# A change to a kernel

A Trainium2 kernel in raw Bass. Each change is traced through the code before it is run; then its result is given, and at the end why.

## The inputs

From the reference program:

~~~python
kernel_name = 'mk_prb_d1_jaxref_r4_513f70'
~~~

The reference program's inputs, by name, type and shape:

~~~text
L0_attn_x: float32 [1, 2048, 512]
L0_attn_slope_rate: float32 [16, 1, 1]
L0_attn_W_qkvu: float32 [2048, 512]
L0_attn_W_out: float32 [512, 512]
L0_ffn_w_router: float32 [512]
L0_ffn_wq: float32 [512, 2048]
L0_ffn_bq: float32 [2048]
L0_ffn_wk: float32 [512, 1024]
L0_ffn_bk: float32 [1024]
L0_ffn_wv: float32 [512, 1024]
L0_ffn_bv: float32 [1024]
L0_ffn_wo: float32 [2048, 512]
L0_ffn_w_gate: float32 [512, 2048]
L0_ffn_w_up: float32 [512, 2048]
L0_ffn_w_down: float32 [2048, 512]
L0_ffn_ln1_w: float32 [512]
L0_ffn_ln2_w: float32 [512]
~~~

## The kernel

This version passes the check below. Parts that the changes do not touch are left out, as marked.

~~~python
import concourse.bass as bass
from concourse import mybir
from contextlib import ExitStack
P = 128
N_TOK, DM = 2048, 512
NH, DH = 16, 32
NK = DM // P
GROUP = 256
G = N_TOK // GROUP
CH = GROUP // P
N_TILES = N_TOK // P
SEL = N_TOK // 8
NS = SEL // P
FH, FKV, FD = 16, 8, 128
NPROJ = 8
PER_SLOT = NPROJ // CH
XT_AHEAD = 4
LN_AHEAD = 5
NX = 3
NBASE = 6
def build(nc, x, WT, WoT, s_hid, s_row, s_head, w_router, wq, bq, wk, bk, wv, bv, wo, w_gate, w_up,
          w_down, ln1, ln2, rope, scores, out):
    f32, f32r, bf16, i32 = mybir.dt.float32, mybir.dt.float32r, mybir.dt.bfloat16, mybir.dt.int32
    ALU, ACT = mybir.AluOpType, mybir.ActivationFunctionType
    V, S, T, Q = nc.vector, nc.scalar, nc.tensor, nc.gpsimd
# ... lines 26 to 31 left out
    with ctx:
        def sb(name, shape, dt=f32, c=ctx):
            return c.enter_context(nc.sbuf_tensor(name, shape, dt))
# ... lines 35 to 39 left out
        XX = sb("XX", [P, 2 * NX, DM])
        small = sb("small", [P, 200])
        taken = [0]
        def col(n):
            taken[0] += n
            assert taken[0] <= 200
            return small[:, taken[0] - n:taken[0]]
# ... lines 47 to 50 left out
        score_all, n_ge, n_gt, n_eq, rank, chosen, place, before = (col(N_TILES) for _ in range(8))
        stats = sb("stats", [P, NX, 6])
        mv = sb("mv", [P, NX, 2])
# ... lines 54 to 64 left out
        KT, QT, UT = (sb(n, [P, 2, NK, GROUP], f32, ca) for n in ("KT", "QT", "UT"))
        VT = sb("VT", [P, 2, CH, DM], f32, ca)
        BASE = sb("BASE", [P, NBASE, DM], f32, ca)
# ... lines 68 to 72 left out
        DEC = sb("DEC", [P, NH, P], f32, ca)
        QD = sb("QD", [P, NK, P], f32, ca)
        KD = sb("KD", [P, DM], f32, ca)
        A = sb("A", [P, NH, P], f32, ca)
        state, state_dec, kv_new = (sb(n, [P, NK, P], f32, ca) for n in ("state", "state_dec", "kv_new"))
        BM = sb("BM", [P, P], f32, ca)
# ... lines 79 to 82 left out
        X, XN = XX[:, 0:NX, :], XX[:, NX:, :]
# ... lines 84 to 101 left out
        CS = sb("CS", [P, 2, SEL], f32, cb)
# ... lines 103 to 110 left out
        ao = sb("ao", [P, NS, DM], f32, cb)
# ... lines 112 to 114 left out
        SM, PR = (sb(n, [P, 2, 3 * P], f32, cb) for n in ("SM", "PR"))
        PN = sb("PN", [P, 2, 3 * P], f32, cb)
# ... lines 117 to 119 left out
        cb.close()
        hs, xsn, xs = XX[:, 0:NS, :], XX[:, NS:2 * NS, :], XX[:, 2 * NS:, :]
        top, ntop, psum_, pinv = (fsmall[:, 4 * n:4 * n + 4].rearrange("p (a b) -> p a b", a=2) for n in range(4))
        sel_score, gate, sumsq, sd_s, r_s = (fsmall[:, 16 + 2 * n:18 + 2 * n] for n in range(5))
        def wide(w):
            return lambda i: w.rearrange("(k p) n -> p k n", p=P)[:, :, i * DM:(i + 1) * DM]
        def tall(w):
            return lambda i: w.rearrange("(h p) n -> p h n", p=P)[:, 4 * i:4 * i + 4, :]
# ... lines 128 to 134 left out
        PT_AT, PV_AT, WO_AT = 2, 3, 4
        STEPS = FH + WO_AT
        units_of_step = {1: (10,), 2: (11,), 3: (12,), 5: (13,), 7: (14,), 9: (15,)}
        def kq_unit(h):
            return 9 + h // 2 if h >= 4 else 6
        def kq_count(u):
            return sum(units[n][0][0] != "V" for n in range(u + 1))
# ... lines 142 to 145 left out
        B = [ctx.enter_context(nc.psum_tensor(f"bank{i}", [P, 512], f32)) for i in range(8)]
        def score_bank(N, half, b):
            return B[2 + b] if half and N >= N_TILES - CH else B[b]
        def xt_bank(M):
            return B[6] if M == 1 else B[5]
        def tiles4(ap):
            return ap.rearrange("p (k m) -> p k m", k=4)
        def sems(names):
            return [ctx.enter_context(nc.semaphore(n)) for n in names.split()]
        class Chain:
            def __init__(self, eng, done):
                self.eng, self.done, self.n = eng, done, 0
            def link(self, ins):
                self.n += 1
                ins.then_inc(self.done, 1)
                self.eng.wait_ge(self.done, self.n)
        x_in = sems("x_in_0 x_in_1 x_in_2")
        const_in, sbc_in, score_out = sems("const_in sbc_in score_out")
        w_raw = sems("w_raw_k w_raw_q w_raw_v w_raw_u w_raw_o")
        stored = sems("stored_even stored_odd")
        raw_in = sems("raw_in_even raw_in_odd")
        part_in, picked, scattered = sems("part_in picked scattered")
        consts, slopes_ok, iota_ok, masks_ok, tok_ok, lag_ok = sems("consts slopes_ok iota_ok masks_ok tok_ok lag_ok")
        decays_ok, dec_ok, bm_ok, causal_ok = sems("decays_ok dec_ok bm_ok causal_ok")
        w_hi, w_lo, w_lo_pool = sems("w_hi w_lo w_lo_pool")
        var_ok, sd_ln_ok, xn_ok, score_ok, base_ok = sems("var_ok sd_ln_ok xn_ok score_ok base_ok")
        xt_ps, xt_hi, xt_lo, proj_ps, proj_sb = sems("xt_ps xt_hi xt_lo proj_ps proj_sb")
        k_hi, q_hi, k_lo, q_lo, q_dec, kt_ps, k_dec = sems("k_hi q_hi k_lo q_lo q_dec kt_ps k_dec")
        s_ps, masked, inter_ps, kv_ps, kv_masked, pv_ps = sems("s_ps masked inter_ps kv_ps kv_masked pv_ps")
        state_dk, state_ok, uo_ok, sq_ok, uo_hi, uo_lo = sems("state_dk state_ok uo_ok sq_ok uo_hi uo_lo")
        rms_ps, sd_o_ok, out_ps, final_ok = sems("rms_ps sd_o_ok out_ps final_ok")
        compared, tied, counted = sems("compared tied counted")
        rank_ok, cnt_ps, oh_ok, idx_ps, idx_ok = sems("rank_ok cnt_ps oh_ok idx_ps idx_ok")
        dve_chain, pool_chain = sems("dve_chain pool_chain")
        fw_hi, fw_lo = sems("fw_hi fw_lo")
        var_s_ok, sd_s_ok, hs_ok, ht_ps, tab_ps = sems("var_s_ok sd_s_ok hs_ok ht_ps tab_ps")
        cs_ok, ht_hi, ht_lo = sems("cs_ok ht_hi ht_lo")
        unit_ps, unit_b, staged_ok, unit_hi, unit_lo = sems("unit_ps unit_b staged_ok unit_hi unit_lo")
        sc_ps, sm_ok, exp_ok, pn_ok, pt_ps, pt_hi, pt_lo = sems("sc_ps sm_ok exp_ok pn_ok pt_ps pt_hi pt_lo")
        ot_ps, ot_hi, ot_lo, wo_ps, gate_ok = sems("ot_ps ot_hi ot_lo wo_ps gate_ok")
        g_ps, u_ps, sg_ok, mt_ok, mt_hi, mt_lo = sems("g_ps u_ps sg_ok mt_ok mt_hi mt_lo")
        down_ps, delta_ok = sems("down_ps delta_ok")
        def last_use(b):
            if b < 0:
                return unit_ps, 0
            k, i = order[b][0], int(order[b][1])
            if k in "KVQ":
                return unit_ps, [u for u, (name, _) in enumerate(units) if name == order[b]][-1] + 1
            return {"O": (wo_ps, 4 * i + 4), "G": (g_ps, 2 * i + 2), "U": (u_ps, 2 * i + 2),
                    "D": (down_ps, i + 1)}[k]
        def proj_tiles(N):
            group = N // CH + 1
            return [NPROJ * group + PER_SLOT * (N % CH) + i for i in range(PER_SLOT)] if group < G else []
        slots_of_chunks = range(-CH, N_TILES)
        block = ctx.enter_context(nc.Block())
        @block.sync
        def _(sp):
            def load_x(M):
                if M >= NX:
                    sp.wait_ge(base_ok, M - NX + 1)
                sp.dma_start(X[:, M % NX, :], x_t[M]).then_inc(x_in[M % NX], 16)
            def load_block(b):
                k = order[b]
                if b >= 2:
                    sp.wait_ge(fw_hi, b - 1), sp.wait_ge(fw_lo, b - 1)
                sp.dma_start(raw[b % 2][:], source[k[0]](int(k[1]))).then_inc(raw_in[b % 2], 16)
            def store(N):
                sp.wait_ge(final_ok, N + 1)
                sp.dma_start(out_t[N], BASE[:, N % NBASE, :]).then_inc(stored[N % 2], 16)
# ... lines 215 to 225 left out
            for N in slots_of_chunks:
                M = N + LN_AHEAD
# ... lines 228 to 240 left out
                if N == N_TILES - CH:
# ... lines 242 to 244 left out
                    sp.wait_ge(counted, N_TILES)
                    sp.dma_start(bqk[:, 0:FKV], bk).then_inc(part_in, 16)
                    sp.dma_start(bqk[:, FKV:], bq).then_inc(part_in, 16)
                    sp.dma_start(ln12[:, 0, :], ln1).then_inc(part_in, 16)
                    sp.dma_start(ln12[:, 1, :], ln2).then_inc(part_in, 16)
                    sp.dma_start(bvb[:], bv.partition_broadcast(P)).then_inc(part_in, 16)
                    load_block(2)
            store(N_TILES - 2)
# ... lines 253 to 259 left out
        def _(act):
            def weights_hi(n):
                act.wait_ge(w_raw[n], 16)
                q = (1, 0, 2, 3, 0)[n]
                dst, src = (Wh[:, :, q * DM:(q + 1) * DM], raw_qkvu[n]) if n < 4 else (Woh[:], raw_wo)
                S.activation(dst, src, ACT.Copy).then_inc(w_hi, 1)
            def ln_sd(first, count):
                act.wait_ge(var_ok, first + count), act.wait_ge(consts, 1)
                s = first % NX
                S.activation(sd_ln[:, s:s + count], mv[:, s:s + count, 1], ACT.Sqrt, bias=eps_ln)\
                    .then_inc(sd_ln_ok, count)
            def xt_high(M):
                act.wait_ge(xt_ps, M + 1)
                act.wait_ge(proj_ps, NPROJ * max(M // CH - 1, 0))
                bank = xt_bank(M)
                S.activation(xTh[:, M // CH % 2, :, M % CH * P:(M % CH + 1) * P], tiles4(bank[:]), ACT.Copy)\
                    .then_inc(xt_hi, 1)
            def evacuate(tile):
# ... lines 278 to 293 left out
                else:
                    dst = {"K": KT, "Q": QT, "U": UT}[name][:, g % 2, 2 * j:2 * j + 2, :].rearrange("p k m -> p (k m)")
                S.activation(dst, B[2 + tile % 2][:], ACT.Silu if name in "KQ" else ACT.Copy).then_inc(proj_sb, 1)
            def k_high(N):
                act.wait_ge(proj_sb, NPROJ * (N // CH) + 2)
                act.wait_ge(s_ps, 2 * N), act.wait_ge(k_lo, N)
                cols = slice(N % CH * P, (N % CH + 1) * P)
                S.activation(kh[:], KT[:, N // CH % 2, :, cols], ACT.Copy).then_inc(k_hi, 1)
            def q_high(N, half):
                act.wait_ge(proj_sb, NPROJ * (N // CH) + 4), act.wait_ge(bm_ok, 1)
                act.wait_ge(s_ps, 2 * N + half), act.wait_ge(q_lo, 2 * N + half)
                cols = slice(N % CH * P, (N % CH + 1) * P)
                for r in range(4):
                    rows = slice(DH * r, DH * r + DH)
                    ins = S.activation(QBh[rows, :, r, :], QT[rows, N // CH % 2, 2 * half:2 * half + 2, cols], ACT.Copy)
                ins.then_inc(q_hi, 1)
            def count_marks(tiles):
                for n in tiles:
                    act.wait_ge(compared, n + 1)
                    S.activation(above_me[n % 2], above_me[n % 2], ACT.Copy, accum_out=n_ge[:, n:n + 1])\
                        .then_inc(counted, 1)
            def rms_sd(N):
                act.wait_ge(rms_ps, N + 1)
                act.wait_ge(final_ok, N)
                S.activation(sd_o, B[7][:, 0:1], ACT.Sqrt, scale=1.0 / DM, bias=eps_rms).then_inc(sd_o_ok, 1)
            def decay_tables(part):
                act.wait_ge(iota_ok, 3), act.wait_ge(lag_ok, 1), act.wait_ge(slopes_ok, 1)
                for h in range(part * NH // 2, (part + 1) * NH // 2):
                    S.activation(DEC[:, h, :], lag, ACT.Exp, scale=nshead[:, h:h + 1])
                if part:
                    for k in range(NK):
                        S.activation(QD[:, k, :], ahead, ACT.Exp, scale=nshid[:, k:k + 1])
                    S.activation(bdec, shid, ACT.Exp, scale=-float(P))
                    S.activation(KD[:], KD[:], ACT.Exp, scale=age).then_inc(decays_ok, 1)
            def block_hi(b):
                act.wait_ge(raw_in[b % 2], 16 * (b // 2 + 1))
                act.wait_ge(*last_use(b - 3))
                S.activation(whi[b % 3][:], raw[b % 2][:], ACT.Copy).then_inc(fw_hi, 1)
            act.wait_ge(consts, 1)
            S.activation(sd_ln[:, NX - 1:NX], eps_ln, ACT.Sqrt)
# ... lines 334 to 339 left out
            for N in slots_of_chunks:
                tiles = proj_tiles(N)
                M = N + LN_AHEAD
# ... lines 343 to 369 left out
                    weights_hi(3)
                if N + XT_AHEAD < N_TILES and N != -1:
                    xt_high(N + XT_AHEAD)
                if tiles and N != -1:
                    evacuate(tiles[2])
                if N == -2:
                    weights_hi(4)
                count_marks(rank_in.get((N, 2), ()))
                if N >= N_TILES - CH:
                    block_hi(N - (N_TILES - CH))
                if N >= 0:
                    act.wait_ge(uo_ok, N + 1)
                    act.wait_ge(rms_ps, N)
                    S.activation(sq[:], tiles4(B[4][:]), ACT.Square).then_inc(sq_ok, 1)
                    act.wait_ge(out_ps, N), act.wait_ge(uo_lo, N)
                    S.activation(uoh[:], uo[:], ACT.Copy).then_inc(uo_hi, 1)
                if tiles:
                    evacuate(tiles[3])
            def norm_sd(n, func_input, scale, bias):
                S.activation(sd_s, func_input, ACT.Sqrt, scale=scale, bias=bias).then_inc(sd_s_ok, 1)
            def hidden_high(n):
                act.wait_ge(ht_ps, n + 1), act.wait_ge(part_in, 16 * 5)
                if n:
                    act.wait_ge(unit_ps, len(units))
                else:
                    act.wait_ge(kt_ps, N_TILES - 1), act.wait_ge(k_lo, N_TILES)
                    act.wait_ge(q_lo, 2 * N_TILES)
                for k in range(NK):
                    ins = S.activation(HTh[:, k, :], B[k // 2][:, (k % 2) * SEL:(k % 2 + 1) * SEL], ACT.Copy,
                                       scale=ln12[:, n, k:k + 1])
                    if k % 2:
                        ins.then_inc(ht_hi, 1)
            def unit_bias(u):
                k, p = units[u]
                if k[0] == "V":
                    return
                act.wait_ge(unit_ps, u + 1)
                if u >= 2:
                    act.wait_ge(staged_ok, u - 1)
                for i in range(2):
                    head = 4 * int(k[1]) + 2 * p + i + (FKV if k[0] == "Q" else 0)
                    ins = S.activation(qb[:, u % 2, i, :], B[u % 2][:, i * SEL:(i + 1) * SEL], ACT.Identity,
                                       bias=bqk[:, head:head + 1])
                ins.then_inc(unit_b, 1)
            def unit_dst(u, part):
                k, p = units[u]
                i = int(k[1])
                if k[0] == "V":
                    return (Vh, Vl)[part][:, p, i * DM:(i + 1) * DM]
                dst = ((KRh, KRl) if k[0] == "K" else (QRh, QRl))[part]
                return dst[:, 4 * i + 2 * p:4 * i + 2 * p + 2, :].rearrange("p h m -> p (h m)")
            def unit_high(u):
                act.wait_ge(staged_ok, u + 1)
                S.activation(unit_dst(u, 0), staged[:, u % 2, :], ACT.Copy).then_inc(unit_hi, 1)
            act.wait_ge(var_s_ok, 1)
            norm_sd(0, mv[:, 0:NS, 1], 1.0, eps_ln)
            rms_sd(N_TILES - 1)
            act.wait_ge(var_s_ok, 2)
            norm_sd(1, sumsq, 1.0 / DM, eps_rms)
            hidden_high(0)
            block_hi(2)
            for u in range(before_heads):
                unit_bias(u)
                if u:
                    unit_high(u - 1)
                if u % 2:
                    block_hi(u // 2 + 3)
            unit_high(before_heads - 1)
            S.activation(gate, sel_score, ACT.Exp, scale=-1.0).then_inc(gate_ok, 1)
            for h in range(STEPS):
                for u in units_of_step.get(h - 1, ()):
                    unit_high(u)
                if h < FH:
                    act.wait_ge(sm_ok, h + 1)
                    if h >= 2:
                        act.wait_ge(pn_ok, h - 1)
                    for t, cols in ((0, slice(0, P)), (1, slice(P, 3 * P))):
                        ins = S.activation(PR[:, h % 2, cols], SM[:, h % 2, cols], ACT.Exp, scale=float(FD) ** -0.5,
                                           bias=ntop[:, h % 2, t:t + 1], accum_out=psum_[:, h % 2, t:t + 1])
                    ins.then_inc(exp_ok, 1)
                p, g = h - PT_AT, h - PV_AT
                if 0 <= p < FH:
                    act.wait_ge(pt_ps, p + 1)
                    if p >= 2:
                        act.wait_ge(ot_ps, p - 1)
                    S.activation(PTh[:, p % 2, :], B[4][:, 0:3 * P], ACT.Copy).then_inc(pt_hi, 1)
                if 0 <= g < FH:
                    act.wait_ge(ot_ps, g + 1)
                    if g >= 2:
                        act.wait_ge(wo_ps, g - 1)
                    S.activation(OTh[:, g % 2, :], B[5][:, 0:SEL], ACT.Copy).then_inc(ot_hi, 1)
                for u in units_of_step.get(h, ()):
                    unit_bias(u)
                if h in split_after:
                    block_hi(block_of[split_after[h]])
            block_hi(14)
            act.wait_ge(var_s_ok, 3)
            norm_sd(2, sumsq, 1.0 / DM, eps_rms)
            hidden_high(1)
            for j in range(4):
                for p in range(2):
                    m = 2 * j + p
                    act.wait_ge(g_ps, m + 1)
                    if m >= 2:
                        act.wait_ge(mt_ok, m - 1)
                    S.activation(sg[:, m % 2, :], B[m % 2][:], ACT.Silu).then_inc(sg_ok, 1)
                block_hi(block_of[f"G{j}"] + 3) if block_of[f"G{j}"] + 3 < len(order) else None
                for p in range(2):
                    m = 2 * j + p
                    act.wait_ge(mt_ok, m + 1)
                    S.activation(QRh[:, 2 * m:2 * m + 2, :].rearrange("p h m -> p (h m)"), staged[:, m % 2, :],
                                 ACT.Copy).then_inc(mt_hi, 1)
                for b in range(block_of[f"G{j}"] + 4, (block_of[f"G{j + 1}"] if j < 3 else len(order)) + 3):
                    if b < len(order):
                        block_hi(b)
        @block.vector
        def _(dve):
            ch = Chain(dve, dve_chain)
            V.memset(eps_ln, 1e-5)
            V.memset(ones1, 1.0)
            V.memset(eps_rms, 1e-6).then_inc(consts, 1)
            def ln_stats(M):
                s = M % NX
                dve.wait_ge(x_in[s], 16 * (M // NX + 1))
                dve.wait_ge(xn_ok, max(M - NX + 1, 0))
                ch.link(V.bn_stats(stats[:, s, :], X[:, s, :]))
                V.bn_aggr(mv[:, s, :], stats[:, s, :]).then_inc(var_ok, 1)
            def ln_norm(M):
                s = M % NX
                dve.wait_ge(sd_ln_ok, M + 1)
                ch.link(V.reciprocal(rstd[:, s:s + 1], sd_ln[:, s:s + 1]))
                if M >= NX:
                    dve.wait_ge(xt_ps, M - NX + 1), dve.wait_ge(base_ok, M - NX + 1)
                V.tensor_scalar(XN[:, s, :], X[:, s, :], mv[:, s, 0:1], rstd[:, s:s + 1], ALU.subtract,
                                ALU.mult).then_inc(xn_ok, 1)
            def router(M):
                dve.wait_ge(const_in, 64), dve.wait_ge(xn_ok, M + 1)
                V.tensor_tensor_reduce(out=kv_new[:].rearrange("p k m -> p (k m)"), in0=XN[:, M % NX, :], in1=wr_b[:],
                                       scale=1.0, scalar=0.0, op0=ALU.mult, op1=ALU.add,
                                       accum_out=score_all[:, M:M + 1]).then_inc(score_ok, 1)
            def xt_low(M):
                at = slice(M % CH * P, (M % CH + 1) * P)
                dve.wait_ge(xt_hi, M + 1)
                V.tensor_tensor(xTl[:, M // CH % 2, :, at], tiles4(xt_bank(M)[:]), xTh[:, M // CH % 2, :, at].bitcast(f32),
                                ALU.subtract).then_inc(xt_lo, 1)
            def weights_lo(n):
                dve.wait_ge(w_hi, n + 1)
                q = (1, 0, 2, 3, 0)[n]
                dst, hi, src = (Wl[:, :, q * DM:(q + 1) * DM], Wh[:, :, q * DM:(q + 1) * DM], raw_qkvu[n]) \
                    if n < 4 else (Wol[:], Woh[:], raw_wo)
                V.tensor_tensor(dst, src, hi.bitcast(f32), ALU.subtract).then_inc(w_lo, 1)
            def compare(tiles):
                for n in tiles:
# ... lines 523 to 532 left out
                    V.scalar_tensor_tensor(out=ties[:, n * P:(n + 1) * P], in0=s_bc[:, n * P:(n + 1) * P], scalar=me,
                                           in1=below[:], op0=ALU.is_equal, op1=ALU.mult,
                                           accum_out=n_eq[:, n:n + 1]).then_inc(tied, 1)
            def choose_tokens():
                dve.wait_ge(counted, N_TILES), dve.wait_ge(tied, N_TILES)
                ch.link(V.tensor_tensor(rank, n_ge, n_eq, ALU.add))
                V.tensor_scalar(chosen, rank, float(SEL), None, ALU.is_lt)
                V.tensor_scalar(chosen_b[:], rank, float(SEL), None, ALU.is_lt).then_inc(rank_ok, 1)
            def place_tokens():
                dve.wait_ge(cnt_ps, 1), dve.wait_ge(rank_ok, 1)
                ch.link(V.tensor_copy(n_gt, B[5][:, N_TILES:2 * N_TILES]))
                ch.link(V.tensor_tensor_scan(before, n_gt, n_ge, 0.0, ALU.add, ALU.bypass))
                ch.link(V.tensor_tensor(before, before, n_gt, ALU.subtract))
                ch.link(V.tensor_tensor(place, B[5][:, 0:N_TILES], before, ALU.add))
                ch.link(V.tensor_scalar(n_eq, chosen, -float(N_TOK), float(N_TOK), ALU.mult, ALU.add))
                ch.link(V.tensor_tensor(place, place, n_eq, ALU.add))
                for n in range(N_TILES):
                    ins = V.tensor_scalar(one_hot[:, n, :], slots[:], place[:, n:n + 1], None, ALU.is_equal)
                ins.then_inc(oh_ok, 1)
            def token_indices():
                dve.wait_ge(idx_ps, 1)
                ch.link(V.tensor_copy(idx_f[:], B[5][:, 0:2 * NS]))
                for t in range(NS):
                    ins = V.scalar_tensor_tensor(out=idx[:, t:t + 1], in0=idx_f[:, 2 * t + 1:2 * t + 2],
                                                 scalar=float(P), in1=idx_f[:, 2 * t:2 * t + 1], op0=ALU.mult,
                                                 op1=ALU.add)
                ins.then_inc(idx_ok, 1)
            def q_low(N, half):
                dve.wait_ge(q_hi, 2 * N + half + 1), dve.wait_ge(s_ps, 2 * N + half)
                cols = slice(N % CH * P, (N % CH + 1) * P)
                for r in range(4):
                    rows = slice(DH * r, DH * r + DH)
                    ins = V.tensor_tensor(QBl[rows, :, r, :], QT[rows, N // CH % 2, 2 * half:2 * half + 2, cols],
                                          QBh[rows, :, r, :].bitcast(f32), ALU.subtract)
                ins.then_inc(q_lo, 1)
            def mask(N, half):
                dve.wait_ge(s_ps, 2 * N + half + 1), dve.wait_ge(pv_ps, N), dve.wait_ge(dec_ok, 1)
                for b in range(2):
                    heads = slice(8 * half + 4 * b, 8 * half + 4 * b + 4)
                    V.tensor_tensor(A[:, heads, :], tiles4(score_bank(N, half, b)[:]), DEC[:, heads, :], ALU.mult)\
                        .then_inc(masked, 1)
            def state_part(N):
                dve.wait_ge(kv_ps, N + 1), dve.wait_ge(bm_ok, 1)
                dve.wait_ge(score_ok, min(N + LN_AHEAD + 1, N_TILES)), dve.wait_ge(state_ok, N)
                V.tensor_tensor(kv_new[:], tiles4(B[6][:]), BM[:].unsqueeze(1).to_broadcast([P, NK, P]), ALU.mult)\
                    .then_inc(kv_masked, 1)
            def final(N):
                dve.wait_ge(out_ps, N + 1), dve.wait_ge(sd_o_ok, N + 1)
                ch.link(V.reciprocal(r_o, sd_o))
                dve.wait_ge(base_ok, N + 1)
                V.scalar_tensor_tensor(out=BASE[:, N % NBASE, :], in0=B[7][:], scalar=r_o, in1=BASE[:, N % NBASE, :],
                                       op0=ALU.mult, op1=ALU.add).then_inc(final_ok, 1)
            for M in range(CH):
                ln_stats(M)
# ... lines 587 to 595 left out
            V.tensor_scalar(nshead, shead, -1.0, None, ALU.mult)
            V.tensor_scalar(nshid, shid, -1.0, None, ALU.mult).then_inc(slopes_ok, 1)
            dve.wait_ge(iota_ok, 3)
            V.tensor_scalar(lag, lag, 0.0, None, ALU.max).then_inc(lag_ok, 1)
# ... lines 600 to 609 left out
            for N in slots_of_chunks:
                M = N + LN_AHEAD
# ... lines 612 to 619 left out
                if 0 <= N < N_TILES - 1:
                    dve.wait_ge(kt_ps, N + 1), dve.wait_ge(kv_ps, N)
                    V.tensor_tensor(kdec[:], B[5][:], KD[:], ALU.mult).then_inc(k_dec, 1)
                if 0 <= N < N_TILES - 1:
                    q_low(N, 1)
# ... lines 625 to 648 left out
                if N == -1:
                    dve.wait_ge(decays_ok, 1), dve.wait_ge(masks_ok, 3)
                    V.tensor_tensor(DEC[:], DEC[:], tri[:].unsqueeze(1).to_broadcast([P, NH, P]), ALU.mult)\
                        .then_inc(dec_ok, 1)
                compare(rank_in.get((N, 2), ()))
                if N >= 0:
                    at = slice(N % CH * P, (N % CH + 1) * P)
                    dve.wait_ge(pv_ps, N + 1), dve.wait_ge(uo_hi, N), dve.wait_ge(uo_lo, N)
                    V.tensor_tensor(uo[:], tiles4(B[4][:]), UT[:, N // CH % 2, :, at], ALU.mult).then_inc(uo_ok, 1)
            dve.wait_ge(picked, 16 * 2 * NS)
            def normed(n, src):
                for t in range(NS):
                    ins = V.tensor_tensor_reduce(out=hs[:, t, :], in0=src[:, t, :], in1=src[:, t, :], scale=1.0,
                                                 scalar=0.0, op0=ALU.mult, op1=ALU.add, accum_out=sumsq[:, t:t + 1])
                ins.then_inc(var_s_ok, 1)
                dve.wait_ge(sd_s_ok, n + 2)
                ch.link(V.reciprocal(r_s, sd_s))
                for t in range(NS):
                    ins = V.tensor_scalar(hs[:, t, :], src[:, t, :], r_s[:, t:t + 1], None, ALU.mult)
                ins.then_inc(hs_ok, 1)
            def hidden_low(n):
                for k in range(NK):
                    dve.wait_ge(ht_hi, NK // 2 * n + k // 2 + 1)
                    V.scalar_tensor_tensor(out=HTl[:, k, :], in0=B[k // 2][:, (k % 2) * SEL:(k % 2 + 1) * SEL],
                                           scalar=ln12[:, n, k:k + 1], in1=HTh[:, k, :].bitcast(f32), op0=ALU.mult,
                                           op1=ALU.subtract).then_inc(ht_lo, 1)
            def low_of(dst, src, high, done):
                V.tensor_tensor(dst, src, high.bitcast(f32), ALU.subtract).then_inc(done, 1)
            for t in range(NS):
                ch.link(V.bn_stats(stats[:, t, :], xs[:, t, :]))
            for t in range(NS):
                ins = V.bn_aggr(mv[:, t, :], stats[:, t, :])
            ins.then_inc(var_s_ok, 1)
            dve.wait_ge(sd_s_ok, 1)
            ch.link(V.reciprocal(r_s, sd_s))
            for t in range(NS):
                ch.link(V.tensor_scalar(xsn[:, t, :], xs[:, t, :], mv[:, t, 0:1], r_s[:, t:t + 1], ALU.subtract,
                                        ALU.mult))
            normed(0, xsn)
            final(N_TILES - 1)
            hidden_low(0)
            dve.wait_ge(final_ok, N_TILES), dve.wait_ge(stored[0], 8 * N_TILES), dve.wait_ge(stored[1], 8 * N_TILES)
            for t in range(NS):
                ch.link(V.tensor_tensor_reduce(out=ao[:, t, :], in0=xsn[:, t, :], in1=wr_b[:], scale=1.0, scalar=0.0,
                                               op0=ALU.mult, op1=ALU.add, accum_out=sel_score[:, t:t + 1]))
            dve.wait_ge(tab_ps, 1)
            V.tensor_copy(CS[:].rearrange("p a m -> p (a m)"), B[2][:]).then_inc(cs_ok, 1)
            def stage(u):
                k, p = units[u]
                if u >= 2:
                    dve.wait_ge(unit_hi, u - 1), dve.wait_ge(unit_lo, u - 1)
                if k[0] == "V":
                    dve.wait_ge(unit_ps, u + 1), dve.wait_ge(part_in, 16 * 5)
                    i = int(k[1])
                    V.tensor_tensor(staged[:, u % 2, :], B[u % 2][:], bvb[:, i * DM:(i + 1) * DM], ALU.add)\
                        .then_inc(staged_ok, 1)
                    return
                dve.wait_ge(unit_b, kq_count(u)), dve.wait_ge(cs_ok, 1)
                dve.wait_ge(staged_ok, u)
                both = qb[:, u % 2]
                half = P // 2
                V.tensor_tensor(rope1[:], both, CS[:, 0, :].unsqueeze(1).to_broadcast([P, 2, SEL]), ALU.mult)
                for a, b in ((0, half), (half, 0)):
                    ins = V.tensor_tensor(rope2[a:a + half], both[b:b + half],
                                          CS[b:b + half, 1, :].unsqueeze(1).to_broadcast([half, 2, SEL]), ALU.mult)
                ch.link(ins)
                V.tensor_tensor(staged[:, u % 2, :].rearrange("p (a m) -> p a m", a=2), rope1[:], rope2[:],
                                ALU.add).then_inc(staged_ok, 1)
            def unit_low(u):
                k, p = units[u]
                i = int(k[1])
                dve.wait_ge(unit_hi, u + 1)
                if k[0] == "V":
                    low_of(Vl[:, p, i * DM:(i + 1) * DM], staged[:, u % 2, :], Vh[:, p, i * DM:(i + 1) * DM], unit_lo)
                else:
                    hi, lo = (KRh, KRl) if k[0] == "K" else (QRh, QRl)
                    heads = slice(4 * i + 2 * p, 4 * i + 2 * p + 2)
                    low_of(lo[:, heads, :], staged[:, u % 2, :].rearrange("p (a m) -> p a m", a=2), hi[:, heads, :],
                           unit_lo)
# ... lines 728 to 733 left out
            for h in range(STEPS):
                if h < FH:
                    dve.wait_ge(sc_ps, h + 1)
                    if h >= 2:
                        dve.wait_ge(exp_ok, h - 1)
                    for t, cols in ((0, slice(0, P)), (1, slice(P, 3 * P))):
                        ins = V.tensor_tensor_reduce(out=SM[:, h % 2, cols], in0=B[2 + h % 2][:, cols], in1=causal[:, cols],
                                                     scale=1.0, scalar=-3.0e38, op0=ALU.add, op1=ALU.max,
                                                     accum_out=top[:, h % 2, t:t + 1])
                    ch.link(ins)
                    V.tensor_scalar(ntop[:, h % 2, :], top[:, h % 2, :], -(float(FD) ** -0.5), None, ALU.mult)\
                        .then_inc(sm_ok, 1)
                for u in units_of_step.get(h - 1, ()):
                    unit_low(u)
                n = h - 1
                if 0 <= n < FH:
                    dve.wait_ge(exp_ok, n + 1)
                    if n >= 2:
                        dve.wait_ge(pt_ps, n - 1)
                    ch.link(V.reciprocal(pinv[:, n % 2, :], psum_[:, n % 2, :]))
                    for t, cols in ((0, slice(0, P)), (1, slice(P, 3 * P))):
                        ins = V.tensor_scalar(PN[:, n % 2, cols], PR[:, n % 2, cols], pinv[:, n % 2, t:t + 1], None,
                                              ALU.mult)
                    ins.then_inc(pn_ok, 1)
                p, g = h - PT_AT, h - PV_AT
                if 0 <= p < FH:
                    dve.wait_ge(pt_hi, p + 1)
                    if p >= 2:
                        dve.wait_ge(ot_ps, p - 1)
                    low_of(PTl[:, p % 2, :], B[4][:, 0:3 * P], PTh[:, p % 2, :], pt_lo)
                if 0 <= g < FH:
                    dve.wait_ge(ot_hi, g + 1)
                    if g >= 2:
                        dve.wait_ge(wo_ps, g - 1)
                    low_of(OTl[:, g % 2, :], B[5][:, 0:SEL], OTh[:, g % 2, :], ot_lo)
                for u in units_of_step.get(h, ()):
                    stage(u)
            dve.wait_ge(gate_ok, 1)
            ch.link(V.tensor_scalar(gate, gate, 1.0, None, ALU.add))
            ch.link(V.reciprocal(gate, gate))
            dve.wait_ge(wo_ps, FH)
            for t in range(NS):
                ins = V.tensor_copy(ao[:, t, :], B[6 + t][:])
            ch.link(ins)
            for t in range(NS):
                ins = V.tensor_tensor(xs[:, t, :], xsn[:, t, :], ao[:, t, :], ALU.add)
            ch.link(ins)
            normed(1, xs)
            hidden_low(1)
            for j in range(4):
                for p in range(2):
                    m = 2 * j + p
                    dve.wait_ge(sg_ok, m + 1), dve.wait_ge(u_ps, m + 1)
                    if m >= 2:
                        dve.wait_ge(mt_hi, m - 1), dve.wait_ge(mt_lo, m - 1)
                    V.tensor_tensor(staged[:, m % 2, :], sg[:, m % 2, :], B[2 + m % 2][:], ALU.mult)\
                        .then_inc(mt_ok, 1)
                for p in range(2):
                    m = 2 * j + p
                    dve.wait_ge(mt_hi, m + 1)
                    low_of(QRl[:, 2 * m:2 * m + 2, :], staged[:, m % 2, :].rearrange("p (a m) -> p a m", a=2),
                           QRh[:, 2 * m:2 * m + 2, :], mt_lo)
            dve.wait_ge(down_ps, 4)
            for t in range(NS):
                ins = V.tensor_tensor(ao[:, t, :], B[6 + t][:], ao[:, t, :], ALU.add)
            ch.link(ins)
            for t in range(NS):
                V.tensor_scalar(hs[:, t, :], ao[:, t, :], gate[:, t:t + 1], None, ALU.mult).then_inc(delta_ok, 1)
        @block.gpsimd
        def _(pool):
            Q.iota(lag, pattern=[[1, P]], base=0, channel_multiplier=-1, allow_small_or_imprecise_dtypes=True)\
                .then_inc(iota_ok, 1)
            Q.iota(ahead, pattern=[[1, P]], base=1, channel_multiplier=0, allow_small_or_imprecise_dtypes=True)\
                .then_inc(iota_ok, 1)
            Q.iota(age, pattern=[[0, 1]], base=1 - P, channel_multiplier=1, allow_small_or_imprecise_dtypes=True)\
                .then_inc(iota_ok, 1)
            Q.memset(ident[:], 0.0).then_inc(pool_chain, 1)
            Q.memset(tri[:], 1.0).then_inc(pool_chain, 1)
            Q.memset(below[:], 1.0).then_inc(pool_chain, 1)
            Q.memset(above[:], 1.0).then_inc(pool_chain, 1)
            Q.memset(ones_sq[:], 1.0)
            pool.wait_ge(pool_chain, 4)
            Q.affine_select(out=ident[:], in_=ident[:], compare_op=ALU.not_equal, fill=1.0, base=0,
                            pattern=[[-1, P]], channel_multiplier=1).then_inc(masks_ok, 1)
# ... lines 818 to 828 left out
            def base(M):
                pool.wait_ge(xn_ok, M + 1)
                if M >= NBASE:
                    pool.wait_ge(stored[M % 2], 16 * ((M - NBASE) // 2 + 1))
                elif M == NBASE - 1:
                    pool.wait_ge(decays_ok, 1)
                Q.tensor_tensor(BASE[:, M % NBASE, :], X[:, M % NX, :], XN[:, M % NX, :], ALU.add)\
                    .then_inc(base_ok, 1)
            def weights_lo(n):
                pool.wait_ge(w_hi, n + 1)
                Q.tensor_tensor(Wl[:, :, n * DM:(n + 1) * DM], raw_qkvu[n], Wh[:, :, n * DM:(n + 1) * DM].bitcast(f32),
                                ALU.subtract).then_inc(w_lo_pool, 1)
            def q_decayed(N):
                pool.wait_ge(inter_ps, N), pool.wait_ge(decays_ok, 1), pool.wait_ge(proj_sb, NPROJ * (N // CH) + 4)
                Q.tensor_tensor(qdec[:], QT[:, N // CH % 2, :, N % CH * P:(N % CH + 1) * P], QD[:], ALU.mult)\
                    .then_inc(q_dec, 1)
            def state_decayed(N):
                pool.wait_ge(state_ok, N), pool.wait_ge(bm_ok, 1)
                Q.tensor_tensor(state_dec[:], state[:], bdec.unsqueeze(2).to_broadcast([P, NK, P]), ALU.mult)\
                    .then_inc(state_dk, 1)
            def new_state(N):
                pool.wait_ge(kv_masked, N + 1), pool.wait_ge(state_dk, N + 1)
                Q.tensor_tensor(state[:], kv_new[:], state_dec[:], ALU.add).then_inc(state_ok, 1)
            def k_low(N):
                pool.wait_ge(k_hi, N + 1)
                Q.tensor_tensor(kl[:], KT[:, N // CH % 2, :, N % CH * P:(N % CH + 1) * P], kh[:].bitcast(f32),
                                ALU.subtract).then_inc(k_lo, 1)
            def uo_low(N):
                pool.wait_ge(uo_hi, N + 1), pool.wait_ge(out_ps, N)
                Q.tensor_tensor(uol[:], uo[:], uoh[:].bitcast(f32), ALU.subtract).then_inc(uo_lo, 1)
            def gather():
                pool.wait_ge(idx_ok, 1)
                for t in range(NS):
                    for dst, src in ((xs[:, t, :], x), (tab[:, t * 2 * FD:(t + 1) * 2 * FD], rope)):
                        Q.indirect_dma_start(out=dst, out_offset=None, in_=src,
                                             in_offset=bass.IndirectOffsetOnAxis(ap=idx[:, t:t + 1], axis=0))\
                            .then_inc(picked, 16)
            def block_lo(b):
                pool.wait_ge(fw_hi, b + 1)
                pool.wait_ge(*last_use(b - 3))
                Q.tensor_tensor(wlo[b % 3][:], raw[b % 2][:], whi[b % 3][:].bitcast(f32), ALU.subtract)\
                    .then_inc(fw_lo, 1)
# ... lines 871 to 903 left out
            for t in range(NS):
                pool.wait_ge(delta_ok, t + 1)
                Q.indirect_dma_start(out=out, out_offset=bass.IndirectOffsetOnAxis(ap=idx[:, t:t + 1], axis=0),
                                     in_=hs[:, t, :], in_offset=None, compute_op=ALU.add).then_inc(scattered, 16)
            pool.wait_ge(scattered, 16 * NS)
        @block.tensor
        def _(pe):
            def split_matmuls(dst, lhs, rhs, first, last):
                (lh, ll), (rh, rl) = lhs, rhs
                T.matmul(dst, lh, rh, start=first, stop=False)
                T.matmul(dst, lh, rl, start=False, stop=False)
                return T.matmul(dst, ll, rh, start=False, stop=last)
            def transposed(M):
                pe.wait_ge(xn_ok, M + 1), pe.wait_ge(masks_ok, 1)
                if M >= 2:
                    pe.wait_ge(xt_lo, M), pe.wait_ge(k_dec, max(M - XT_AHEAD + 1, 0))
                for k in range(NK):
                    ins = T.transpose(xt_bank(M)[:, k * P:(k + 1) * P], XN[:, M % NX, k * P:(k + 1) * P], ident[:])
                ins.then_inc(xt_ps, 1)
            def nothing(step):
                pass
# ... lines 925 to 955 left out
            def score(N, half):
                pe.wait_ge(k_hi, N + 1), pe.wait_ge(q_hi, 2 * N + half + 1)
                pe.wait_ge(k_lo, N + 1), pe.wait_ge(q_lo, 2 * N + half + 1)
                if half and N >= N_TILES - CH:
                    pe.wait_ge(masked, 4 * N), pe.wait_ge(proj_sb, NPROJ * G)
                else:
                    pe.wait_ge(masked, 4 * N + 2 * half)
                for b in range(2):
                    j = 2 * half + b
                    ins = split_matmuls(score_bank(N, half, b)[:], (kh[:, j, :], kl[:, j, :]),
                                        [q[:, b].rearrange("p r m -> p (r m)") for q in (QBh, QBl)], True, True)
                ins.then_inc(s_ps, 1)
            def rms(N, step):
                if step == 2:
                    pe.wait_ge(sq_ok, N + 1), pe.wait_ge(final_ok, N), pe.wait_ge(consts, 1)
                if step % 3 == 2:
                    k = step // 3
                    ins = T.matmul(B[7][:, 0:1], sq[:, k, :], ones1, start=k == 0, stop=k == NK - 1)
                    if k == NK - 1:
                        ins.then_inc(rms_ps, 1)
            def project_out(N):
                pe.wait_ge(uo_hi, N + 1), pe.wait_ge(uo_lo, N + 1), pe.wait_ge(sd_o_ok, N + 1), pe.wait_ge(w_lo, 3)
                for k in range(NK):
                    ins = split_matmuls(B[7][:], (uoh[:, k, :], uol[:, k, :]), (Woh[:, k, :], Wol[:, k, :]),
                                        k == 0, k == NK - 1)
                ins.then_inc(out_ps, 1)
            def inside(N, step):
                if step == 2:
                    pe.wait_ge(masked, 4 * N + 4)
                if step % 3 == 2:
                    j = step // 3
                    for r in range(4):
                        h = 4 * j + r
                        ins = T.matmul(B[4][DH * r:DH * r + DH, j * P:(j + 1) * P],
                                       VT[:, N // CH % 2, N % CH, DH * h:DH * h + DH], A[:, h, :], start=False,
                                       stop=True, skip_group_check=True)
                    if j == NK - 1:
                        ins.then_inc(pv_ps, 1)
            transposed(0)
            transposed(1)
            for N in slots_of_chunks:
# ... lines 997 to 1030 left out
                if N == N_TILES - 1:
                    pe.wait_ge(oh_ok, 1)
                    for t in range(NS):
                        for n in range(N_TILES):
                            ins = T.matmul(B[5][:, 2 * t:2 * t + 2], one_hot[:, n, t * P:(t + 1) * P], tok2[:, n, :],
# ... lines 1036 to 1050 left out
                    transposed(N + XT_AHEAD)
                if tiles:
                    project(tiles[2], lambda step: inside(N, step))
                    project(tiles[3])
                else:
                    for step in range(3 * NK):
                        inside(N, step)
            for step in range(3 * NK):
                rms(N_TILES - 1, step)
            project_out(N_TILES - 1)
            def block_ready(b):
                pe.wait_ge(fw_hi, b + 1), pe.wait_ge(fw_lo, b + 1)
            def hidden_transposed(n):
                pe.wait_ge(hs_ok, n + 1)
                pe.wait_ge(masked, 4 * N_TILES)
                if n == 0:
                    pe.wait_ge(final_ok, N_TILES)
                for k in range(NK):
                    for t in range(NS):
                        at = (k % 2) * SEL + t * P
                        ins = T.transpose(B[k // 2][:, at:at + P], hs[:, t, k * P:(k + 1) * P], ident[:])
                ins.then_inc(ht_ps, 1)
            def pair(bank, b, p):
                for i in range(2):
                    cols = slice((2 * p + i) * P, (2 * p + i + 1) * P)
                    for k in range(NK):
                        ins = split_matmuls(bank[:, i * SEL:(i + 1) * SEL], (whi[b % 3][:, k, cols], wlo[b % 3][:, k, cols]),
                                            (HTh[:, k, :], HTl[:, k, :]), k == 0, k == NK - 1)
                return ins
            def unit(u):
                k, p = units[u]
                b = block_of[k]
                block_ready(b)
                if u >= 2:
                    if units[u - 2][0][0] == "V":
                        pe.wait_ge(staged_ok, u - 1)
                    else:
                        pe.wait_ge(unit_b, kq_count(u - 2))
                if k[0] == "V":
                    for n in range(NK):
                        rows = slice(p * P, (p + 1) * P)
                        ins = split_matmuls(B[u % 2][:], (HTh[:, n, rows], HTl[:, n, rows]),
                                            (whi[b % 3][:, n, :], wlo[b % 3][:, n, :]), n == 0, n == NK - 1)
                else:
                    ins = pair(B[u % 2], b, p)
                ins.then_inc(unit_ps, 1)
            pe.wait_ge(picked, 16 * 2 * NS), pe.wait_ge(masked, 4 * N_TILES)
            for half in range(2):
                for t in range(NS):
                    at = half * SEL + t * P
                    ins = T.transpose(B[2][:, at:at + P], tab[:, t * 2 * FD + half * P:t * 2 * FD + (half + 1) * P],
# ... lines 1102 to 1107 left out
            for h in range(STEPS):
                if h < FH:
                    kv = h // (FH // FKV)
                    pe.wait_ge(unit_lo, kq_unit(h)), pe.wait_ge(cs_ok, 1)
                    if h >= 2:
# ... lines 1113 to 1121 left out
                p = h - PT_AT
                if 0 <= p < FH:
                    pe.wait_ge(pn_ok, p + 1), pe.wait_ge(pt_lo, p)
                    for n in range(3):
                        ins = T.transpose(B[4][:, n * P:(n + 1) * P], PN[:, p % 2, n * P:(n + 1) * P], ident[:])
                    ins.then_inc(pt_ps, 1)
                g = h - PV_AT
                if 0 <= g < FH:
                    kv = g // (FH // FKV)
                    cols = slice(kv * FD, (kv + 1) * FD)
                    pe.wait_ge(pt_lo, g + 1), pe.wait_ge(ot_lo, g)
# ... lines 1133 to 1137 left out
                if g >= 0:
# ... lines 1139 to 1141 left out
                    pe.wait_ge(ot_lo, g + 1)
                    for t in range(NS):
                        rows = slice(t * P, (t + 1) * P)
                        ins = split_matmuls(B[6 + t][:], (OTh[:, g % 2, rows], OTl[:, g % 2, rows]),
                                            (whi[b % 3][:, g % 4, :], wlo[b % 3][:, g % 4, :]), g == 0, g == FH - 1)
                    ins.then_inc(wo_ps, 1)
            hidden_transposed(1)
            pe.wait_ge(ht_hi, NK), pe.wait_ge(ht_lo, 2 * NK)
            def gate_up(j):
                for k, done, first in (("G", g_ps, 0), ("U", u_ps, 2)):
                    b = block_of[f"{k}{j}"]
                    block_ready(b)
                    for p in range(2):
                        m = 2 * j + p
                        if m >= 2:
                            pe.wait_ge(sg_ok if k == "G" else mt_ok, m - 1)
                        ins = pair(B[first + m % 2], b, p)
                        ins.then_inc(done, 1)
            def down(j):
                b = block_of[f"D{j}"]
                block_ready(b)
                pe.wait_ge(mt_hi, 2 * j + 2), pe.wait_ge(mt_lo, 2 * j + 2)
                if j == 0:
                    pe.wait_ge(hs_ok, 2)
                for i in range(4):
                    for t in range(NS):
                        rows = slice(t * P, (t + 1) * P)
                        ins = split_matmuls(B[6 + t][:], (QRh[:, 4 * j + i, rows], QRl[:, 4 * j + i, rows]),
                                            (whi[b % 3][:, i, :], wlo[b % 3][:, i, :]), j == 0 and i == 0,
                                            j == 3 and i == 3)
                ins.then_inc(down_ps, 1)
            for k in order[block_of["G0"]:]:
                if k[0] == "G":
                    gate_up(int(k[1]))
                elif k[0] == "D":
                    down(int(k[1]))
_NAMES = ("w_router", "wq", "bq", "wk", "bk", "wv", "bv", "wo", "w_gate", "w_up", "w_down")
def kernel(**inputs):
    import numpy as np
    import concourse.bacc as bacc
    from concourse.bass_utils import run_bass_kernel_spmd as run
    W = {k: np.asarray(v) for k, v in inputs.items()}
    slopes = W["L0_attn_slope_rate"].reshape(NH)
    per_feature = np.repeat(slopes, DH)
    tile_major = lambda a, n: a.reshape(n, P).T
# ... lines 1187 to 1195 left out
    }
    data["bq"], data["bk"] = tile_major(data["bq"], FH), tile_major(data["bk"], FKV)
    data = {"in_" + k: np.ascontiguousarray(v) for k, v in data.items()}
    nc = bacc.Bacc("TRN2", target_bir_lowering=False, num_devices=1)
    args = {n[3:]: nc.dram_tensor(n, a.shape, mybir.dt.from_np(a.dtype), kind="ExternalInput").ap()
            for n, a in data.items()}
    scores = nc.dram_tensor("scores", [N_TOK], mybir.dt.float32).ap()
    out = nc.dram_tensor("out", [N_TOK, DM], mybir.dt.float32, kind="ExternalOutput").ap()
# ... lines 1204 to 1207 left out
~~~

## The check

Each version is built for the chip and then run in the instruction-level simulator with its race detector on. The run must end, and the outputs must be finite and agree with the reference within bounds. A version can fail by a data race, a semaphore race, a deadlock, NaN or inf, wrong values, a read of memory that it has not written, or a refusal by the build. The simulator fills memory that was never written with NaN and refuses most reads of bytes that still belong to an earlier tile. The race detector takes semaphore waits and drains, with what follows from them, as order. Queue order serves between TensorE's matmuls and transposes, except in the row-tile case below; on another engine it does not order a compute instruction's write after an earlier compute instruction's read, whatever the distance. It also counts as data races, when nothing orders them, two engines on one PSUM bank and 32-partition quadrant, reads included; two matmuls from different row tiles of one tiling mode into one bank and quadrant; and two Pool instructions in which different Q7 cores both read or both write the same 16 partitions, the cores being counted from each operand's start partition. A wait on an engine's compute instruction covers its earlier compute instructions. Most reads of SBUF or PSUM bytes last written under another tensor's name are refused, padding included.

## Change 1, to the kernel above

~~~diff
--- before.py
+++ after.py
@@ -183,7 +183,7 @@
         unit_ps, unit_b, staged_ok, unit_hi, unit_lo = sems("unit_ps unit_b staged_ok unit_hi unit_lo")
         sc_ps, sm_ok, exp_ok, pn_ok, pt_ps, pt_hi, pt_lo = sems("sc_ps sm_ok exp_ok pn_ok pt_ps pt_hi pt_lo")
         ot_ps, ot_hi, ot_lo, wo_ps, gate_ok = sems("ot_ps ot_hi ot_lo wo_ps gate_ok")
-        g_ps, u_ps, sg_ok, mt_ok, mt_hi, mt_lo = sems("g_ps u_ps sg_ok mt_ok mt_hi mt_lo")
+        ao_ok, g_ps, u_ps, sg_ok, mt_ok, mt_hi, mt_lo = sems("ao_ok g_ps u_ps sg_ok mt_ok mt_hi mt_lo")
         down_ps, delta_ok = sems("down_ps delta_ok")
         def last_use(b):
             if b < 0:
@@ -388,13 +388,14 @@
             def norm_sd(n, func_input, scale, bias):
                 S.activation(sd_s, func_input, ACT.Sqrt, scale=scale, bias=bias).then_inc(sd_s_ok, 1)
             def hidden_high(n):
-                act.wait_ge(ht_ps, n + 1), act.wait_ge(part_in, 16 * 5)
+                act.wait_ge(part_in, 16 * 5)
                 if n:
                     act.wait_ge(unit_ps, len(units))
                 else:
                     act.wait_ge(kt_ps, N_TILES - 1), act.wait_ge(k_lo, N_TILES)
                     act.wait_ge(q_lo, 2 * N_TILES)
                 for k in range(NK):
+                    act.wait_ge(ht_ps, NK // 2 * n + k // 2 + 1)
                     ins = S.activation(HTh[:, k, :], B[k // 2][:, (k % 2) * SEL:(k % 2 + 1) * SEL], ACT.Copy,
                                        scale=ln12[:, n, k:k + 1])
                     if k % 2:
@@ -462,9 +463,13 @@
                     unit_bias(u)
                 if h in split_after:
                     block_hi(block_of[split_after[h]])
-            block_hi(14)
+            act.wait_ge(wo_ps, FH)
+            for t in range(NS):
+                ins = S.activation(ao[:, t, :], B[6 + t][:], ACT.Copy)
+            ins.then_inc(ao_ok, 1)
             act.wait_ge(var_s_ok, 3)
             norm_sd(2, sumsq, 1.0 / DM, eps_rms)
+            block_hi(14)
             hidden_high(1)
             for j in range(4):
                 for p in range(2):
@@ -675,15 +680,17 @@
             def low_of(dst, src, high, done):
                 V.tensor_tensor(dst, src, high.bitcast(f32), ALU.subtract).then_inc(done, 1)
             for t in range(NS):
-                ch.link(V.bn_stats(stats[:, t, :], xs[:, t, :]))
+                ins = V.bn_stats(stats[:, t, :], xs[:, t, :])
+            ch.link(ins)
             for t in range(NS):
                 ins = V.bn_aggr(mv[:, t, :], stats[:, t, :])
             ins.then_inc(var_s_ok, 1)
             dve.wait_ge(sd_s_ok, 1)
             ch.link(V.reciprocal(r_s, sd_s))
             for t in range(NS):
-                ch.link(V.tensor_scalar(xsn[:, t, :], xs[:, t, :], mv[:, t, 0:1], r_s[:, t:t + 1], ALU.subtract,
-                                        ALU.mult))
+                ins = V.tensor_scalar(xsn[:, t, :], xs[:, t, :], mv[:, t, 0:1], r_s[:, t:t + 1], ALU.subtract,
+                                      ALU.mult)
+            ch.link(ins)
             normed(0, xsn)
             final(N_TILES - 1)
             hidden_low(0)
@@ -773,10 +780,7 @@
             ch.link(V.reciprocal(gate, gate))
             dve.wait_ge(wo_ps, FH)
             for t in range(NS):
-                ins = V.tensor_copy(ao[:, t, :], B[6 + t][:])
-            ch.link(ins)
-            for t in range(NS):
-                ins = V.tensor_tensor(xs[:, t, :], xsn[:, t, :], ao[:, t, :], ALU.add)
+                ins = V.tensor_tensor(xs[:, t, :], xsn[:, t, :], B[6 + t][:], ALU.add)
             ch.link(ins)
             normed(1, xs)
             hidden_low(1)
@@ -793,7 +797,7 @@
                     dve.wait_ge(mt_hi, m + 1)
                     low_of(QRl[:, 2 * m:2 * m + 2, :], staged[:, m % 2, :].rearrange("p (a m) -> p a m", a=2),
                            QRh[:, 2 * m:2 * m + 2, :], mt_lo)
-            dve.wait_ge(down_ps, 4)
+            dve.wait_ge(down_ps, 4), dve.wait_ge(ao_ok, 1)
             for t in range(NS):
                 ins = V.tensor_tensor(ao[:, t, :], B[6 + t][:], ao[:, t, :], ALU.add)
             ch.link(ins)
@@ -1069,7 +1073,8 @@
                     for t in range(NS):
                         at = (k % 2) * SEL + t * P
                         ins = T.transpose(B[k // 2][:, at:at + P], hs[:, t, k * P:(k + 1) * P], ident[:])
-                ins.then_inc(ht_ps, 1)
+                    if k % 2:
+                        ins.then_inc(ht_ps, 1)
             def pair(bank, b, p):
                 for i in range(2):
                     cols = slice((2 * p + i) * P, (2 * p + i + 1) * P)
@@ -1162,7 +1167,7 @@
                 block_ready(b)
                 pe.wait_ge(mt_hi, 2 * j + 2), pe.wait_ge(mt_lo, 2 * j + 2)
                 if j == 0:
-                    pe.wait_ge(hs_ok, 2)
+                    pe.wait_ge(hs_ok, 2), pe.wait_ge(ao_ok, 1)
                 for i in range(4):
                     for t in range(NS):
                         rows = slice(t * P, (t + 1) * P)
~~~

### Trace

**Step 1. The hunks in order.**
- Sems: `ao_ok` is added.
- `hidden_high`: the `ht_ps` wait moves into the k loop, with value `NK // 2 * n + k // 2 + 1`. Banks B[0] and B[1], buffer `HTh`.
- ACT after the head loop: waits `wo_ps` for FH, copies B[6] and B[7] into `ao`, increments `ao_ok`. `block_hi(14)` moves below `norm_sd(2, ...)`.
- DVE statistics: one link after both `bn_stats`, and one after both `xsn` writes. Buffers `stats`, `mv`, `xsn`.
- DVE after `wo_ps`: the copy to `ao` is gone, and `xs = xsn + B[6 + t]` reads PSUM directly.
- DVE tail: adds a wait on `ao_ok` of 1.
- PE `hidden_transposed`: `ht_ps` is incremented after each odd k.
- PE `down(0)`: adds a wait on `ao_ok` of 1.

**Step 2. Is there room for one more semaphore?** The printed `sems(...)` lists hold about 110 names with `ao_ok`. The Trainium skill's overview gives 256 per NeuronCore, of which some are reserved, so a margin remains.

**Step 3. Do the `ht_ps` counts agree?** NK is 4. For n=0, PE increments after k=1 and k=3, reaching 1 and 2, and ACT waits 1, 1, 2, 2. For n=1, PE reaches 3 and 4, and ACT waits 3, 3, 4, 4. Each increment follows all four transposes into bank k//2, so bank 0 is complete at 1 (or 3) and bank 1 at 2 (or 4). While ACT reads B[0], PE may write B[1], which is a different bank. DVE's `hidden_low` waits `ht_hi` for `NK // 2 * n + k // 2 + 1`, and ACT increments that only after its second read of the same bank. DVE on B[0] therefore meets ACT only on B[1]. No printed line outside these functions waits on `ht_ps`. The counts fit.

**Step 4. Is `HTh` overwritten too early now that the `ht_ps` wait is finer?** For n=1 the line `act.wait_ge(unit_ps, len(units))` still stands before the loop, so every unit matmul has read `HTh`. For n=0 the waits on `kt_ps`, `k_lo` and `q_lo` remain as well. This point holds.

**Step 5. Does one link cover two `bn_stats`?** The second carries the increment to `dve_chain`, and DVE waits for it before `bn_aggr`. A wait on an engine's compute instruction covers its earlier compute instructions, so `stats[:, 0, :]` is ordered too. The two `xsn` writes touch t=0 and t=1 separately, read `r_s` after its own link, and are followed by a link before `normed(0, xsn)` reads them. Nothing in the first `tensor_scalar` feeds the second. Both merged links are sound.

**Step 6. Can moving `block_hi(14)` close a cycle?** ACT now waits `wo_ps` of 16 and `var_s_ok` of 3 before splitting block 14. The 16 units make 8 blocks of K, Q and V; 16 heads at four per tall block make 4 O blocks, so blocks 0 to 11 serve attention. Block 14 should belong to the G, U and D part; `order` itself is left out. PE's last `wo_ps` needs `pt_lo`, `ot_lo` and an O block, none later than 11. `var_s_ok` of 3 comes from DVE's `normed(1, xs)`, which needs `gate_ok` (incremented by ACT before its head loop) and `wo_ps`. ACT's `ot_hi` work for g=15 sits at h=18, inside STEPS = 20, before the new wait. Pool's block 14 may wait longer for `fw_hi`, but none of these conditions leads back to it. No cycle appears.

**Step 7. Are the operands legal?** ACT reads fp32 PSUM and writes fp32 `ao` in SBUF. DVE's `tensor_tensor` takes `xsn` from SBUF and B[6 + t] from PSUM, one PSUM input, which the PSUM page of the Trainium skill allows.

**Step 8. Is `ao` itself ordered?** DVE earlier used `ao` as scratch in the linked `tensor_tensor_reduce`. ACT's copy comes after it has waited for `sm_ok`, which DVE increments after those links. DVE's final read waits `ao_ok` of 1, the only increment, placed on the t=1 copy and covering t=0. `ao` is ordered both ways.

**Step 9. What orders the two readers of B[6] and B[7]?** After `wo_ps` reaches 16:
- ACT: `act.wait_ge(wo_ps, FH)`, then `S.activation(ao[:, t, :], B[6 + t][:], ACT.Copy)` for t=0, 1, then `ao_ok`.
- DVE: `dve.wait_ge(wo_ps, FH)`, then `V.tensor_tensor(xs[:, t, :], xsn[:, t, :], B[6 + t][:], ALU.add)` for t=0, 1.

Could DVE's read come after ACT's by a wait? Before it DVE waits only `gate_ok` of 1, incremented ahead of ACT's head loop, its own chain for `gate`, and `wo_ps`. Its wait on `ao_ok` stands much later, beside `down_ps`. Could ACT's copy come after DVE's read? ACT's next wait, `var_s_ok` of 3, stands after both copies; the DVE signals it took inside the loop all precede DVE's add. Neither direction has an edge.

Both instructions cover all 128 partitions of B[6], then of B[7]. The PSUM page of the Trainium skill counts ScalarE reading with VectorE reading on one bank and quadrant as a collision, with wrong data for the readers. The check counts the same pair as a data race. Since both engines are released by one `wo_ps` value, actual overlap is also likely.

**Step 10. What of PE's later write to these banks?** `down(0)` waits `hs_ok` of 2, following DVE's add through `normed(1, xs)`, and `ao_ok` of 1, following ACT's copies. DVE's last read of B[6 + t] waits `down_ps` of 4. Those are closed.

**Step 11. Weighing.** The `ht_ps` split, merged links, moved `block_hi(14)` and `ao` ordering hold. The unordered pair on B[6] and B[7] exists on every schedule, since no semaphore joins ACT's copies and DVE's adds, and it is met before the feed-forward part. The forecast is a data race reported as a PSUM bank conflict between ScalarE and VectorE.

Verdict before the run: it fails with a data race (chance of passing: 4 in 100).

### Result

The version failed with a data race.

~~~text
PsumBankConflict: PSUM bank conflict (core 0): Activation READ(bank6) and the earlier DVE READ(bank6) both use PSUM bank 6, partitions 0-31, and nothing orders them: the earlier instruction is DVE instruction #729 and engine Activation is only synchronized with DVE instructions through #726.
Prior Instruction I-2973 : DVE TensorTensor wait:S[wo_ps]>=16 out=[dt.float32@XX_set+2048:[[3072, 128], [1, 512]]] in=[dt.float32@XX_set+1024:[[3072, 128], [1, 512]], dt.float32@bank6_set:[[512, 128], [1, 512]]] op=AluOpType.add 
Current Instruction I-1366 : ACT Activation wait:S[wo_ps]>=16 out=[dt.float32@ao_set:[[1024, 128], [1, 512]]] in=[dt.float32@bank6_set:[[512, 128], [1, 512]], 0, 1, 0] func=ActivationFunctionType.Copy 
~~~

## Trying a fix

Step 9 found this fault. The message pairs DVE instruction #729, the add reading bank6, with Activation's Copy into `ao`, both behind `wo_ps` of 16. Activation is synchronized with DVE only through #726, so nothing orders its read after that add.

~~~diff
--- before.py
+++ after.py
@@ -464,10 +464,10 @@
                 if h in split_after:
                     block_hi(block_of[split_after[h]])
+            act.wait_ge(var_s_ok, 3)
+            norm_sd(2, sumsq, 1.0 / DM, eps_rms)
             act.wait_ge(wo_ps, FH)
             for t in range(NS):
                 ins = S.activation(ao[:, t, :], B[6 + t][:], ACT.Copy)
             ins.then_inc(ao_ok, 1)
-            act.wait_ge(var_s_ok, 3)
-            norm_sd(2, sumsq, 1.0 / DM, eps_rms)
             block_hi(14)
             hidden_high(1)
~~~

`var_s_ok` of 3 follows the DVE link after both adds, so Activation's copies now come after the reads of B[6] and B[7]. `down(0)` still waits for `ao_ok`, and neither the adds nor `normed(1, xs)` needs it, so no cycle arises. No count changes. The remaining risk is a second fault hidden by the first, perhaps in the finer `ht_ps` handoff or left-out lines; the printed waits there appear complete. Chance of passing: 93 in 100.

The patched version passed the check.

The run confirms that the wait on VectorE's third `var_s_ok` orders the copies after both adds and closes no cycle; the patched version was not run on a chip. The patch cures the fault. It gives up any overlap of the copies with the adds and with the sums of squares in `normed(1, xs)`. `block_hi(14)` stood behind the copies and behind the `var_s_ok` wait in change 1 already, and still does. The rest of change 1 stays, no hunk tested alone.

## Why change 1 failed

The deciding rule, that two engines may not read one bank and quadrant unordered, stands in the check and in the PSUM page that step 9 names. Before the change only VectorE read these banks at this point. A chip can be harmed too, where the two reads overlap in time: that page reports that ScalarE reads against VectorE reads raised `PSUM_COLLISION`, and that colliding readers mostly get wrong data. This kernel was not run on a chip.

The trace in hindsight. The forecast was right. Step 9 decided it: it set the two `wo_ps` waits side by side, looked for an edge in either direction and found none. Recounted: the `sems` lists hold 110 names with `ao_ok`; `ht_ps` reaches 2 and then 4; g=15 in `ot_hi` falls at h=18, below STEPS = 20. Step 6 placed block 14 past the attention blocks although `order` is left out; the patched version keeps `block_hi(14)` behind `var_s_ok` of 3 and its run ended, so this wait makes no cycle in the simulator. The split `ht_ps` counts, the merged links and the `ao_ok` waits also stand in the patched version, which passed.

To carry over. Whenever two engines access one PSUM bank and quadrant, even if both only read, look for an order between the two accesses, made by a semaphore wait or by what follows from one. A shared wait on the producing matmul orders neither after the other. Moving one evacuation to another engine while the old engine still reads the bank is one way to lose that order.
